# A change to a kernel

A Trainium2 kernel in Tile. Each change is traced through the code before it is run; then its result is given, and at the end why.

## The inputs

From the reference program:

~~~python
kernel_name = 'mk_early_fusion_d2_tok_img256_23ad08'
~~~

The reference program's inputs, by name, type and shape:

~~~text
x: float32 [16, 1, 336, 336]
txt: float32 [16, 128, 256]
L0_tok_conv_w: float32 [4, 1, 2, 2]
L0_tok_conv_b: float32 [4]
L0_tok_wq: float32 [256, 256]
L0_tok_bq: float32 [256]
L0_tok_wk: float32 [256, 256]
L0_tok_bk: float32 [256]
L0_tok_wv: float32 [256, 256]
L0_tok_bv: float32 [256]
L0_tok_wo: float32 [256, 256]
L0_tok_bo: float32 [256]
L0_attn_w_qkv: float32 [768, 256]
L0_attn_b_qkv: float32 [768]
L0_attn_rel_pos: float32 [8, 127]
L0_attn_w_out: float32 [256, 256]
L0_attn_b_out: float32 [256]
L0_ffn_gate_w: float32 [256, 8]
L0_ffn_gate_b: float32 [8]
L0_ffn_W1: float32 [8, 256, 512]
L0_ffn_b1: float32 [8, 512]
L0_ffn_W2: float32 [8, 512, 256]
L0_ffn_b2: float32 [8, 256]
L1_attn_Wk1: float32 [256, 256]
L1_attn_bk1: float32 [256]
L1_attn_Wk2: float32 [256, 64]
L1_attn_bk2: float32 [64]
L1_attn_Wq1: float32 [256, 256]
L1_attn_bq1: float32 [256]
L1_attn_Wq2: float32 [256, 64]
L1_attn_bq2: float32 [64]
L1_attn_Wv: float32 [256, 256]
L1_attn_bv: float32 [256]
L1_attn_ln_w: float32 [256]
L1_attn_ln_b: float32 [256]
L1_attn_Wo: float32 [256, 256]
L1_attn_bo: float32 [256]
L1_ffn_W_ih: float32 [1024, 256]
L1_ffn_W_hh: float32 [1024, 256]
L1_ffn_b_ih: float32 [1024]
L1_ffn_b_hh: float32 [1024]
L1_ffn_W_lin: float32 [2, 256]
L1_ffn_b_lin: float32 [2]
L1_ffn_fw_att: float32 [1, 256]
L1_ffn_bw_att: float32 [1, 256]
~~~

## The kernel

This version passes the check below. Parts that the changes do not touch are left out, as marked.

~~~python
from contextlib import ExitStack
import numpy as np
import concourse.bass as bass
import concourse.tile as tile
from concourse import mybir
from concourse.masks import make_identity
from concourse._compat import with_exitstack
F32 = mybir.dt.float32
BF16 = mybir.dt.bfloat16
AF = mybir.ActivationFunctionType
ALU = mybir.AluOpType
AX = mybir.AxisListType
PSUM = bass.MemoryType.PSUM
D = 256
T = 569
NIMG = 441
NH = 8
E = 8
HID = 512
EPS = 1e-5
PI_BELOW = 3.1415925
ROUND = 12582912.0
NC = 9
COLS = NC * 128
_COL_WIDTHS = [
# ... lines 26 to 29 left out
COL = {}
# ... lines 31 to 34 left out
NCOL = _n
GROUPS = [[8, 0, 1, 2, 3, 4, 5, 6, 7]]
BLOCKS = [(0, 32)] + [(32 + 64 * i, 64) for i in range(8)] + [(544, 25)]
STEPS = 8
UNITS_OF = [[(u, min(STEPS, n - u)) for u in range(0, n, STEPS)] for _, n in BLOCKS]
RUNS = []
for _j, (_, _n) in enumerate(BLOCKS):
# ... lines 42 to 45 left out
TILE = 256
REGION = [8 * 128 * len(g) + TILE for g in GROUPS]
WHOLE = [(2 * 8 * 128 * len(g) - E * TILE // 2 + TILE - 1) // TILE for g in GROUPS]
TILES = [
    w + (2 * 8 * 128 * len(g) + E * (TILE // 2 - 1)) // (TILE // 2) - 2 * w for w, g in zip(WHOLE, GROUPS)
]
WPACK = 2 * HID + 4 + 4 * D + D
ROW = {n: i * D for i, n in enumerate(["bo", "b_out"])}
NROW = 2 * D
WIDE = D + 2
KEPT = 1 + 8 * NC * 128
EDGES = [110, 220, 330]
SPANS = [(0, 110), (111, 220), (221, 330), (331, 441)]
FLOW = {n: i * D for i, n in enumerate(["l1_bv", "l1_bo"])}
# ... lines 60 to 63 left out
NFLOW = FLOW["region"] + len(GROUPS) * E
def time_of_rows():
    seq = np.zeros(COLS, np.int64)
    tok = np.zeros(COLS, np.int64)
    for c in range(8):
        seq[c * 128 : (c + 1) * 128] = np.arange(128) // 64
        tok[c * 128 : (c + 1) * 128] = 32 + 64 * c + np.arange(128) % 64
    for s in range(2):
        at = 1024 + 64 * s
        seq[at : at + 64] = s
        tok[at : at + 64] = np.concatenate([544 + np.arange(25), np.full(7, -1), np.arange(32)])
    return seq, tok
UNITS = np.arange(D).reshape(4, 2, 32).transpose(1, 0, 2).reshape(-1)
ENGINES = {
    mybir.EngineType.PE, mybir.EngineType.DVE, mybir.EngineType.Activation, mybir.EngineType.Pool
}
COLUMN = 0.00169
TURN = 0.11
HOP = 0.06
OVERLAP = {"PE": 0.0, "DVE": 0.08, "ACT": 0.1, "POOL": 0.03}
DRAIN = 0.17
TO_TILES = {None: 0.0, "all": 0.0, "32": 0.11, "64": 0.15}
FROM_TILES = {None: 0.0, "all": 0.0, "32": 0.18, "64": 0.19}
SAME_TILES = 0.3
AHEAD = 1.0
STEP = {
# ... lines 90 to 103 left out
}
def uses(engine):
    return [engine[:-1], "+"] if engine[-1] == "+" else [engine]
class Stream:
    def __init__(self, steps, chain=False):
        self.steps, self.chain = steps, chain
        self.head, self.ready, self.over, self.rank = None, 0.0, False, 0
class Order:
    def __init__(self, usual=None):
        self.usual = usual
        self.free = dict.fromkeys(("PE", "DVE", "ACT", "POOL", "+"), 0.0)
        self.events, self.ends = {}, dict.fromkeys(STEP, 0.0)
        self.now, self.table, self.tiles, self.chosen = 0.0, None, None, None
        self.spare = 0.1
        self.forks, self.held, self.freed = [], set(), {}
    def mark(self, event, after=0.0):
        self.events[event] = self.now + after
    def fork(self, steps):
        s = Stream(steps)
        s.ready, s.rank = self.now + HOP, self.current.rank
        self.forks.append(s)
    def unlock(self, name):
        self.held.discard(name)
        self.freed[name] = self.now
    def past(self, event):
        return self.events.get(event, self.now + 1) <= self.now
    def advance(self, s):
        self.now, self.current = s.ready, s
        s.head = next(s.steps, None)
        s.over = s.head is None
        self.settle(s)
    def settle(self, s):
        while s.head is not None and s.head[0] in ("at", "lock", "pause", "rank"):
# ... lines 137 to 150 left out
    def blocked(self, s):
        return s.over or s.head[0] in ("at", "lock")
    def limits(self, s):
        free, ends, first = dict(self.free), dict(self.ends), {}
        names = list(STEP)
        at = names.index(s.head)
# ... lines 157 to 174 left out
        while self.forks or not all(s.over for s in (until or streams)):
# ... lines 176 to 198 left out
                    other = kind != self.tiles if engine == "PE" else kind not in (None, self.table)
                    if other:
                        us += 1.3 if engine != "PE" else FROM_TILES[self.tiles] + TO_TILES[kind]
# ... lines 202 to 232 left out
def kernel_body(ctx: ExitStack, tc: tile.TileContext, a: dict, out: bass.AP):
    nc = tc.nc
    NB = out.shape[0]
    NP = NB // 2
    const = ctx.enter_context(tc.tile_pool(name="const", bufs=1))
    ident = const.tile([128, 128], F32, name="ident")
    make_identity(nc, ident)
    cols = const.tile([128, NCOL], F32, name="cols")
    nc.sync.dma_start(cols, a["cols"])
    flow = const.tile([128, NFLOW], F32, name="flow")
    nc.scalar.dma_start(flow, a["flow"].to_broadcast([128, NFLOW]))
    mhalf = const.tile([128, NC], F32, name="mhalf")
    nc.vector.memset(mhalf, -0.5)
    def col(name, i=0, lo=0, hi=128):
        return cols[lo:hi, COL[name] + i : COL[name] + i + 1]
    def row(name, n=D, lo=0, hi=128):
        return rows[lo:hi, ROW[name] : ROW[name] + n]
    def frow(name, n=D, at=0):
        return flow[:, FLOW[name] + at : FLOW[name] + at + n]
    first_part = ExitStack()
    hp = first_part.enter_context(tc.tile_pool(name="hp", bufs=1))
    ps = first_part.enter_context(tc.tile_pool(name="first_ps", bufs=1, space=PSUM))
    rows = hp.tile([128, NROW], F32, name="rows")
    nc.scalar.dma_start(rows, a["rows"].to_broadcast([128, NROW]))
    def load_kxn(pool, name, k, n, eng=None):
        t = pool.tile([128, k, n], F32, name=name)
        (eng or nc.sync).dma_start(t, a[name].rearrange("(k p) n -> p k n", p=128))
        return t
    def place_of(name, slot):
        return ps.tile([128, 512], F32, name=name, tag=f"first{slot}", bufs=1)
    taps = {}
    def load_taps(b):
        taps[b] = hp.tile([128, 4, 2, NIMG], F32, name=f"taps{b}", tag="taps", bufs=2)
        nc.sync.dma_start(taps[b], a["taps"][b].rearrange("p (i k t) -> p i k t", i=4, k=2))
    NG = len(GROUPS)
    dram = ctx.enter_context(tc.tile_pool(name="dram", bufs=1, space=bass.MemoryType.DRAM))
    HD = [dram.tile([128, NC, D], F32, name=f"HD{p}") for p in range(NP)]
    XS = [dram.tile([E * r + TILE, WIDE], F32, name=f"XS{g}") for g, r in enumerate(REGION)]
    YT = dram.tile([3 * KEPT + max(TILES) * TILE, D], F32, name="YT")
    route = tc.alloc_tile_pool(name="route", bufs=1, side="right")
    tiling = tc.alloc_tile_pool(name="tiling", bufs=1, side="right")
    share = route.tile([128, NP, 2, NC], F32, name="share")
    slot = route.tile([128, NP, 2, NC], F32, name="slot")
    place0 = route.tile([128, 1, E], F32, name="place0")
    before = route.tile([128, E, E], F32, name="before")
    strict = route.tile([128, 128], F32, name="strict")
    ones = route.tile([128, 128], F32, name="ones")
    between = route.tile([128, 1], F32, name="between")
    zeros = route.tile([128, TILE // 128, WIDE], F32, name="zeros")
    gw = route.tile([128, 2, E], F32, name="gw")
    def fill(g, ins):
        tc.declare_no_dep(ins.ins, group=f"fill{g}", reason="rows apart")
        tc.add_to_no_dep_group(f"fill{g}", ins.ins)
    def keep(ins):
        tc.declare_no_dep(ins.ins, group="kept rows", reason="rows apart")
        tc.add_to_no_dep_group("kept rows", ins.ins)
    first = Order()
    H, XN, LG, made = {}, {}, {}, []
    CHUNKS = [7, 0, 1, 2, 3, 4, 5, 6, 8]
    PARTS = [(p, 0, NC) for p in range(NP - 1)] + [(NP - 1, lo, hi) for lo, hi in ((0, 4), (4, 7), (7, NC))]
    WINDOWS = 4
    ROWS, XNS = 18, 4
    xns = {}
    def unit(n):
        p, i = divmod(n, NC)
        return (p, CHUNKS[i]) if p < NP - 1 else (p, i)
    def rows_of(p, c):
        while len(made) >= ROWS:
            before = ("normed", *made[len(made) - ROWS])
            if before in first.events:
                break
            yield "at", before
        made.append((p, c))
        H[p, c] = hp.tile([128, D + E + 1], F32, name=f"h{p}_{c}", tag="h", bufs=ROWS)
        return H[p, c]
# ... lines 308 to 322 left out
    def setup():
        load_taps(0)
        edges = tmp.tile([128, 4, NB, 6], F32, name="edges")
        nc.scalar.dma_start(edges, a["edges"].rearrange("p (i b x) -> p i b x", i=4, b=NB))
        ew = tmp.tile([128, 5, 6], F32, name="ew")
        nc.scalar.dma_start(ew, a["edge_w"].rearrange("p (i x) -> p i x", i=5))
        wq = load_kxn(tmp, "tok_wq", 2, D)
        wk = load_kxn(tmp, "tok_wk", 2, D)
# ... lines 331 to 337 left out
        wmask = tmp.tile([128, 64], F32, name="wmask")
# ... lines 339 to 358 left out
        part = tmp.tile([128, NB, 6], F32, name="edge_part")
# ... lines 360 to 394 left out
        for m in range(2):
            mm = place_of(f"wout_t{m}", 5)
            woutT = tmp.tile([128, 2, 128], F32, name=f"woutT{m}")
# ... lines 398 to 407 left out
        for name in ("bv", "vb", "ob"):
            every[name] = tmp.tile([128, 2, 128], F32, name=f"{name}_every")
# ... lines 410 to 423 left out
        nc.vector.tensor_copy(win_b[:, D:], mm[:, D : D + E])
    def wait_for_units(p, kind="token", units=range(7)):
        for c in units:
            yield "at", (kind, p, c)
    def features():
        for b in range(NB):
            if b > 3:
                yield from wait_for_units(b // 2 - 2)
            fT = fTs[b] = wk.tile([128, 2, NIMG], F32, name=f"fT{b}", tag="fT", bufs=4)
            src = taps.pop(b)
# ... lines 434 to 451 left out
    def projections():
        for b in range(NB):
            p, s = divmod(b, 2)
            yield "at", ("features", b)
            if p:
                yield from wait_for_units(p - 1)
            fT = fTs[b]
            for m in range(2):
# ... lines 460 to 474 left out
            V = TV[s] = wk.tile([128, 4, D], F32, name=f"tV{b}", tag=f"tV{s}", bufs=1)
# ... lines 476 to 494 left out
    def tokens(slot):
        last = NIMG - 384
        for n in range(slot, 7 * NP, 2):
# ... lines 498 to 501 left out
            for m in range(2):
                yield "PE", 0.76, "64"
# ... lines 504 to 508 left out
            top = wk.tile([128, 1], F32, name=f"ttop{n}", tag=f"ttop{slot}", bufs=1)
            yield "DVE", 0.61
            nc.vector.tensor_reduce(top, sc[:, :NIMG], AX.X, ALU.max, negate=True)
            P = wk.tile([128, NIMG], F32, name=f"tP{n}", tag=f"tP{slot}", bufs=1)
            share_ = wk.tile([128, 1], F32, name=f"tsum{n}", tag=f"tsum{slot}", bufs=1)
# ... lines 514 to 522 left out
            PT = wk.tile([128, 4, 128], F32, name=f"tPT{n}", tag=f"tPT{slot}", bufs=1)
            yield "ACT", 0.5
            nc.scalar.copy(PT[:, :3, :], pt[:, :3, :])
            yield "ACT", 0.28
            nc.scalar.copy(PT[:last, 3, :], pt[:last, 3, :])
            mm = place_of(f"tav{n}", 4 + slot)[:, :D]
            for t in range(4):
                m = min(128, NIMG - 128 * t)
                yield "PE", 0.44, "64"
# ... lines 532 to 543 left out
            for q, i in to:
# ... lines 545 to 547 left out
                )
            first.mark(("token", p, c))
    def norm(h, to, name, slot):
        st = wk.tile([128, 6], F32, name=f"{name}_st", tag=f"st{slot}", bufs=1)
        yield "DVE", 0.43
        nc.vector.bn_stats(st, h[:, :D])
        mv = wk.tile([128, 2], F32, name=f"{name}_mv", tag=f"mv{slot}", bufs=1)
        yield "DVE", 0.18
        nc.vector.bn_aggr(mv, st)
        rstd = wk.tile([128, 1], F32, name=f"{name}_rstd", tag=f"rstd{slot}", bufs=1)
        yield "POOL", 0.85 if name[0] == "r" else 1.28
        over = mv[:, 1:2]
        nc.gpsimd.tensor_scalar(over, over, EPS, None, ALU.add)
        nc.gpsimd.tensor_tensor(rstd, over, mhalf[:, :1], ALU.pow)
        if name[0] == "w":
            nc.gpsimd.tensor_tensor(h[:, D + E :], over, half, ALU.pow)
        yield "DVE+", 0.5
        nc.vector.tensor_scalar(to, h[:, :D], mv[:, 0:1], rstd, ALU.subtract, ALU.mult)
        return rstd
    def norms():
        for n in range(NC * NP):
            p, c = unit(n)
            if n >= XNS:
                yield "at", ("turned", *unit(n - XNS))
            yield "at", ("token", p, min(c, 6)) if c != 7 else ("text", p)
            xn = xns[p, c] = wk.tile([128, D], F32, name=f"wxn{p}_{c}", tag="wxn", bufs=XNS)
            yield from norm(H[p, c], xn, f"w{p}_{c}", "w")
            first.mark(("columns", p, c))
    def sent_rows(p, c, h, slot):
        if p not in XN:
            if p > 1:
                yield "at", ("sent", p - 2)
            if p not in XN:
                LG[p] = wk.tile([128, NC, E], F32, name=f"LG{p}", tag="LG", bufs=2)
                XN[p] = xnp.tile([128, NC, WIDE], F32, name=f"XN{p}", tag="XN", bufs=2)
                yield "POOL", 0.2
                nc.gpsimd.tensor_copy(XN[p][:, :, D], cols[:, COL["row"] + NC * p : COL["row"] + NC * (p + 1)])
        rstd = yield from norm(h, XN[p][:, c, :D], f"r{p}_{c}", slot)
        yield "DVE", 0.19
        nc.vector.scalar_tensor_tensor(
            LG[p][:, c, :], h[:, D : D + E], rstd, frow("gate_b", E), ALU.mult, ALU.add
        )
        first.mark(("normed", p, c))
    def half_of_keys(u, kb, qk, rows, engine):
        for r in rows:
            own = slice(32 * r, 32 * r + 32)
            yield engine, 0.4
            (nc.scalar.copy if engine == "ACT" else nc.vector.tensor_copy)(
                kb[own, :, :, r, :], qk[own, 1].rearrange("p m (w x) -> p m w x", w=2)
            )
        first.mark(("keys", u, engine))
    def windows(slot):
        kb, vb = KB[slot], VB[slot]
        for n in range(slot, NC * NP, WINDOWS):
# ... lines 602 to 609 left out
            xT = wk.tile([128, 2, 128], F32, name=f"wxT{u}", tag=f"wxT{slot}", bufs=1)
# ... lines 611 to 614 left out
            for m in range(2):
                for j in range(2):
                    for k in range(2):
                        yield "PE", 0.25
# ... lines 619 to 622 left out
            q = wk.tile([128, 2, 128], F32, name=f"wq{u}", tag=f"wq{slot}", bufs=1)
# ... lines 624 to 640 left out
            S = wk.tile([128, NH, 64], F32, name=f"wS{u}", tag=f"wS{slot}", bufs=1)
# ... lines 642 to 656 left out
            for k in range(2):
                yield "PE", 0.06, "64"
# ... lines 659 to 663 left out
            top = wk.tile([128, NH], F32, name=f"wtop{u}", tag=f"wtop{slot}", bufs=1)
            yield "DVE", 0.68
            nc.vector.tensor_reduce(top, S, AX.X, ALU.max)
            yield "DVE", 0.2
# ... lines 668 to 670 left out
            for odd in range(2):
                own = slice(64 * odd, 64 * odd + 64)
                yield "ACT", 0.4
                nc.scalar.copy(
                    vb[own, :, :, odd, :], v[own].rearrange("p w (g d) -> p w g d", g=4)
                )
            yield "POOL+", 1.06
            nc.gpsimd.tensor_tensor(S, S, top.unsqueeze(2).to_broadcast([128, NH, 64]), ALU.subtract)
            yield "ACT", 0.63
            nc.scalar.activation(S, S, AF.Exp)
            rs = wk.tile([128, NH], F32, name=f"wrs{u}", tag=f"wrs{slot}", bufs=1)
# ... lines 682 to 693 left out
            PT = wk.tile([128, 4, 128], F32, name=f"wPT{u}", tag=f"wPT{slot}", bufs=1)
# ... lines 695 to 707 left out
            AT = wk.tile([128, 2, 128], F32, name=f"wAT{u}", tag=f"wAT{slot}", bufs=1)
# ... lines 709 to 720 left out
    def routing():
        for p, lo, hi in PARTS:
# ... lines 723 to 726 left out
            red = wk.tile([128, n], F32, name=f"red{u}", tag="red", bufs=1)
# ... lines 728 to 739 left out
            gt = wk.tile([128, n, E, E], F32, name=f"gt{u}", tag="gt", bufs=1)
            eq = wk.tile([128, n, E, E], F32, name=f"eq{u}", tag="eq", bufs=1)
# ... lines 742 to 751 left out
            rank = wk.tile([128, n, E], F32, name=f"rank{u}", tag="rank", bufs=1)
            yield "DVE", 0.75
            nc.vector.tensor_reduce(rank, gt, AX.X, ALU.add)
            picked = wk.tile([128, 2, n, E], F32, name=f"picked{u}", tag="picked", bufs=1)
            one, two = picked[:, 0], picked[:, 1]
            both = wk.tile([128, n, E], F32, name=f"both{u}", tag="both", bufs=1)
# ... lines 758 to 761 left out
            ahead = wk.tile([128, n + 1, E], F32, name=f"ahead{u}", tag="ahead", bufs=1)
# ... lines 763 to 774 left out
            place = wk.tile([128, n, E], F32, name=f"place{u}", tag="place", bufs=1)
# ... lines 776 to 781 left out
            part = wk.tile([128, 2, n, E], F32, name=f"part{u}", tag="part", bufs=1)
# ... lines 783 to 796 left out
            at = wk.tile([128, 2, n], mybir.dt.int32, name=f"at{u}", tag="at", bufs=3)
# ... lines 798 to 800 left out
    def send(p, lo, hi, at):
        for c in range(lo, hi):
            for i in range(2):
                yield "POOL", 1.27
                fill(0, nc.gpsimd.indirect_dma_start(
                    out=XS[0],
                    out_offset=bass.IndirectOffsetOnAxis(ap=at[:, i, c - lo : c - lo + 1], axis=0),
                    in_=XN[p][:, c, :], in_offset=None,
                ))
                nc.gpsimd.memset(between, 0.0)
        if hi == NC:
            first.mark(("sent", p))
    with tc.manual_schedule(engines=ENGINES):
        wqkv = hp.tile([128, 2, 3 * D], F32, name="wqkv")
        wout = hp.tile([128, 2, D + E], F32, name="wout")
        rel = hp.tile([128, NH, 64], F32, name="rel")
        relm = hp.tile([128, NH, 64], F32, name="relm")
        QK = hp.tile([128, 2, D], F32, name="QK")
        VO = hp.tile([128, 2, D], F32, name="VO")
        qb = hp.tile([128, 2], F32, name="qb")
        tok_b = hp.tile([128, D], F32, name="tok_b")
        win_b = hp.tile([128, D + E], F32, name="win_b")
        half = hp.tile([128, 1], F32, name="half")
        mixed = hp.tile([128, NB, 2, len(EDGES)], F32, name="mixed")
        QT = [hp.tile([128, 2, 448], F32, name=f"tQ{s}") for s in range(2)]
        KB = [hp.tile([128, 2, 2, 4, 64], F32, name=f"KB{i}") for i in range(WINDOWS)]
        VB = [hp.tile([128, 2, 4, 2, 32], F32, name=f"VB{i}") for i in range(WINDOWS)]
        fTs, TV = {}, [None, None]
        with tc.tile_pool(name="tok_w", bufs=1) as tmp:
            setup()
        wk = first_part.enter_context(tc.tile_pool(name="first", bufs=1))
        xnp = tc.alloc_tile_pool(name="sent", bufs=1, side="right")
# ... lines 833 to 838 left out
    HB = [dram.tile([128, D], F32, name=f"HB{p}") for p in range(NP)]
    HF = [dram.tile([NB, n, D], F32, name=f"HF{j}") for j, (_, n) in enumerate(BLOCKS)]
    XCD = [dram.tile([8, NB, n, 96], F32, name=f"XCD{j}") for j, (_, n) in enumerate(BLOCKS)]
    XO_AT = [NB * (BLOCKS[0][1] + 4 * at) * 64 for at, _ in BLOCKS]
    XOD = dram.tile([XO_AT[-1] + 4 * NB * BLOCKS[-1][1] * 64], F32, name="XOD")
    def own_part(block):
        n = BLOCKS[block][1]
        v = XOD[XO_AT[block] : XO_AT[block] + 4 * NB * n * 64]
        return v.rearrange("(q b t x) -> q b t x", q=4, b=NB, x=64)
    def own_and_ahead(j, u, n):
        row = BLOCKS[j][1] * 64
        v = XOD[XO_AT[j] - NB * row + 64 * u :]
        return bass.AP(v.tensor, v.offset, [[NB * row, 4], [row, 2 * NB], [1, n * 64]])
    PHD = dram.tile([128, 2, NP * 128], F32, name="PHD")
    VD = dram.tile([128, NP, D], F32, name="VD")
    PD = dram.tile([128, sum(map(len, UNITS_OF)), D], F32, name="PD")
    ls = ctx.enter_context(tc.tile_pool(name="lstm", bufs=1))
    ps = ctx.enter_context(tc.tile_pool(name="flow_ps", bufs=1, space=PSUM))
    Whh = ls.tile([128, 2, 4 * D], F32, name="W_hh")
    wl = ls.tile([128, 2, 128], F32, name="wl")
    lin = ls.tile([128, 2, 2], F32, name="lin")
    shut = ls.tile([128, 1], F32, name="shut")
    weights = ls.tile([128, 3, 2], F32, name="weights")
    begins = {n: ls.tile([128, NB * (n + 1)], F32, name=f"begins{n}") for n in {n for _, _, n in RUNS}}
    XC = [ls.tile([128, STEPS, 96], F32, name=f"xc{i}") for i in range(2)]
    XO = [ls.tile([128, STEPS, 64], F32, name=f"xo{i}") for i in range(2)]
    nil = ls.tile([128, 96], BF16, name="nil")
    GC = ps.tile([128, 512], F32, name="gates")
    GO = ps.tile([128, 512], F32, name="out_gate")
    XS_OF = [ls.tile([128, 2, 2 * STEPS, 2 * NB], F32, name=f"X{i}") for i in range(4)]
    one3 = ls.tile([128, 128], BF16, name="one3")
    lstm_b = ls.tile([128, 4 * D], F32, name="lstm_b")
    bias3 = {n: ls.tile([128, 2, D], BF16, name=f"{n}3") for n in ("l1_bv", "l1_bo")}
    bg = ExitStack()
    l1w = bg.enter_context(tc.tile_pool(name="l1w", bufs=1))
    Wih = l1w.tile([128, 2, 4 * D], F32, name="W_ih")
    l1 = {n: l1w.tile([128, 2, D], F32, name=n) for n in ("Wk1", "Wq1", "Wv", "Wo")}
    l1["W2"] = l1w.tile([128, 2, 2, 64], F32, name="W2")
    masks = l1w.tile([128, 2, 128], F32, name="masks")
    none = l1w.tile([128, 1], F32, name="none")
    S = [l1w.tile([128, 2, 2, D], F32, name=f"S{p}") for p in range(0, NP, 2)]
    def cell_columns(w):
        return w.rearrange("p (i r) -> p i r", i=2)[:, :, :384].rearrange("p i (a x) -> p i a x", a=4)
    def out_columns(w):
        return w.rearrange("p (i r) -> p i r", i=2)[:, :, 384:]
    def prepare(mo):
        yield "at", ("tile", 0, 1)
        def kxn(n):
            return a[n].rearrange("(k p) n -> p k n", p=128)
        lb = S[0].rearrange("p i k d -> p (i k d)")
        nc.sync.dma_start(lin, kxn("W_lin"))
        for t, of in ((lstm_b, 0), (lb, 1)):
# ... lines 891 to 898 left out
        yield "at", ("tile", 0, 12)
# ... lines 900 to 910 left out
        for i, of, by in ((0, weights[:, 0, :], 0.5), (1, by_unit[1], -0.5), (2, by_unit[1], 0.5)):
# ... lines 912 to 934 left out
        for n, t in bias3.items():
# ... lines 936 to 938 left out
            pieces = mo.tile([1, 3, D], BF16, name=n + "_pieces", tag="pieces", bufs=1)
# ... lines 940 to 955 left out
    def product(out, lhsT, rhs, start, stop):
        for m in range(0, out.shape[0], 32):
            own = slice(m, min(m + 32, out.shape[0]))
            nc.tensor.matmul(out[own], lhsT[:, own], rhs, start=start, stop=stop)
    def bank(name, slot):
        return ps.tile([128, 512], F32, name=name, tag=f"bank{slot}", bufs=1)
    plan = Order(usual="32")
    def experts(g, mo, slots):
        NT, whole, most = TILES[g], WHOLE[g], E * REGION[g]
        bounded = "counts are bounded by the number of rows"
        behind = tiling.tile([128, E], mybir.dt.int32, name=f"behind{g}", tag="behind", bufs=1)
        nc.vector.tensor_copy(behind, place0[:, g, :])
        _, at = nc.values_load_multi_w_load_instructions(
            behind[0:1, :], engines=[mybir.EngineType.Activation], min_val=0, max_val=most - TILE,
            skip_runtime_bounds_check_because=bounded,
        )
        between_ = tiling.tile([128, E], F32, name=f"between{g}", tag="between", bufs=1)
# ... lines 973 to 977 left out
        count = tiling.tile([128, E], F32, name=f"count{g}", tag="count", bufs=1)
# ... lines 979 to 981 left out
        warm = tiling.tile([128, 1], F32, name=f"warm{g}", tag="warm", bufs=1)
        nc.scalar.activation(warm, count[:, :1], AF.Gelu)
        plan.table = "gelu"
        half = TILE // 2
        halves = tiling.tile([128, E], F32, name=f"halves{g}", tag="halves", bufs=1)
        need = tiling.tile([128, E], F32, name=f"need{g}", tag="need", bufs=1)
        for to, x, by, off in (
            (halves, count, 1.0 / half, 0.5 - 0.5 / half), (need, halves, 0.5, -0.25)
        ):
# ... lines 991 to 993 left out
        end = tiling.tile([128, E + 1], F32, name=f"end{g}", tag="end", bufs=1)
        nc.vector.memset(end[:, 0:1], 0.0)
        nc.vector.tensor_tensor_scan(end[:, 1:], ones[:, :E], need, 0.0, ALU.mult, ALU.add)
        past = tiling.tile([128, NT, E], F32, name=f"past{g}", tag="past", bufs=1)
        expert = tiling.tile([128, NT], F32, name=f"expert{g}", tag="expert", bufs=1)
        first = tiling.tile([128, NT], F32, name=f"first{g}", tag="first", bufs=1)
        where = tiling.tile([128, 2, NT], mybir.dt.int32, name=f"where{g}", tag="where", bufs=1)
# ... lines 1001 to 1021 left out
        used = tiling.tile([128, E + 1], F32, name=f"used{g}", tag="used", bufs=1)
        begin = tiling.tile([128, E + 1], F32, name=f"begin{g}", tag="begin", bufs=1)
        left = tiling.tile([128, E], F32, name=f"left{g}", tag="left", bufs=1)
# ... lines 1025 to 1047 left out
        spare = tiling.tile([128, 2, NT], F32, name=f"spare{g}", tag="spare", bufs=1)
# ... lines 1049 to 1052 left out
        def planned(i, lo, hi, top):
            return nc.values_load_multi_w_load_instructions(
                where[0:1, i, lo:hi], engines=[mybir.EngineType.SP], min_val=0, max_val=top,
                skip_runtime_bounds_check_because=bounded,
            )[1]
        loaded, bufs = [], slots + 1
        def rows_in(j):
            return 2 if j < whole else 1
# ... lines 1061 to 1064 left out
        def weights(j, e=None):
            e = planned(1, j, j + 1, E - 1)[0] if e is None else e
            w = mo.tile([128, WPACK], F32, name=f"w{g}_{j}", tag="w", bufs=bufs)
            nc.sync.dma_start(w, a["wpack"][bass.ds(e, 1)].rearrange("e p n -> (e p) n"))
            return w
        def load(n, w=None):
            j = order[n]
            at = planned(0, j, j + 1, most)[0]
            xs = mo.tile([128, 2, WIDE], F32, name=f"xs{g}_{j}", tag="xs", bufs=bufs)
            n = rows_in(j)
            nc.sync.dma_start(
                xs[:, :n, :], XS[g][bass.ds(at, 128 * n), :].rearrange("(i p) d -> p i d", p=128)
            )
            loaded.append((xs, weights(j) if w is None else w))
# ... lines 1079 to 1081 left out
        def back_to_rows(j, ys, to):
            for i in range(rows_in(j)):
                yield "POOL", 1.27
                keep(nc.gpsimd.indirect_dma_start(
                    out=YT, out_offset=bass.IndirectOffsetOnAxis(ap=to[:, i : i + 1], axis=0),
                    in_=ys[:, i, :], in_offset=None,
                ))
                nc.gpsimd.memset(between, 0.0)
        def tiles(slot):
            for at, j in list(enumerate(order))[slot::slots]:
# ... lines 1092 to 1116 left out
                xT = mo.tile([128, 2, TILE], F32, name=f"xt{g}_{j}", tag=f"xt{slot}", bufs=1)
                xT = xT[:, :, : 128 * n]
                nc.vector.tensor_copy(xT, tr[:, :, : 128 * n])
                second = mo.tile([128, 2], F32, name=f"second{g}_{j}", tag=f"second{slot}", bufs=1)
# ... lines 1121 to 1125 left out
                to = mo.tile([128, 2], mybir.dt.int32, name=f"to{g}_{j}", tag=f"rows{slot}", bufs=2)
                yield "DVE", 0.2
                nc.vector.tensor_tensor(second[:, :n], second[:, :n], xs[:, :n, D], ALU.add)
                apart = mo.tile([128, 2], F32, name=f"apart{g}_{j}", tag=f"apart{slot}", bufs=1)
# ... lines 1130 to 1135 left out
                hT = mo.tile([128, 4, TILE], F32, name=f"hT{g}_{j}", tag=f"hT{slot}", bufs=1)
# ... lines 1137 to 1161 left out
                ys = mo.tile([128, 2, D], F32, name=f"ys{g}_{j}", tag=f"ys{slot}", bufs=2)
# ... lines 1163 to 1168 left out
    def copy(to, src, scale=None, bias=None):
        if plan.chosen == "DVE":
            if scale is None:
                nc.vector.tensor_copy(to, src)
            else:
                nc.vector.tensor_scalar(to, src, scale, bias, ALU.mult, ALU.add)
        elif scale is None:
            nc.scalar.copy(to, src)
        else:
            nc.scalar.activation(to, src, AF.Identity, scale=scale, bias=bias)
    last_kept, last_state = {}, {}
    def stats(src, name, slot, scale=None):
        n = src.shape[1]
        mv = wk.tile([128, 2, 2], F32, name=name + "_mv", tag=f"mv{slot}", bufs=1)
        st = wk.tile([128, 2, 6], F32, name=name + "_st", tag=f"st{slot}", bufs=1)
# ... lines 1184 to 1189 left out
        rstd = wk.tile([128, 2], F32, name=name + "_rstd", tag=f"rstd{slot}", bufs=1)
# ... lines 1191 to 1200 left out
    def norm(src, mv, rstd, name, slot):
        xn = wk.tile([128, 2, D], F32, name=name, tag=f"xn{slot}")
        if name[0] == "r":
            less = wk.tile([128, 2], F32, name=name + "_less", tag=f"less{slot}", bufs=1)
            yield "DVE", 0.17
            nc.vector.scalar_tensor_tensor(
                less, mv[:, :, 0], -1.0, rstd, ALU.mult, ALU.mult
            )
            for c in range(src.shape[1]):
                yield "DVE/ACT", 0.54, 0.46
                copy(xn[:, c, :], src[:, c, :], rstd[:, c : c + 1], less[:, c : c + 1])
            return xn
        for c in range(src.shape[1]):
            yield "DVE+", 0.42
            nc.vector.tensor_scalar(
                xn[:, c, :], src[:, c, :], mv[:, c, 0:1], rstd[:, c : c + 1],
                ALU.subtract, ALU.mult,
            )
        return xn
    def turn(xn, name, slot, n=2):
        tr = bank(name, slot)[:, : 256 * n].rearrange("p (k n) -> p k n", k=2)
        for c in range(n):
            for k in range(2):
                yield "PE", TURN, "all"
                nc.tensor.transpose(
                    tr[:, k, c * 128 : (c + 1) * 128], xn[:, c, k * 128 : (k + 1) * 128], ident
                )
        return tr
    def front(p, c, n, at, slot):
        u = f"{p}_{c}"
        both = slice(at, at + 2)
        if slot in last_kept:
            yield "at", last_kept[slot]
        last_kept[slot] = ("kept", p, c)
        h = wk.tile([128, 2, D], F32, name=f"fh{u}", tag=f"fh{slot}")
# ... lines 1236 to 1238 left out
        for j in range(2):
            y = wk.tile([128, 2, D], F32, name=f"yg{u}_{j}", tag=f"yg{slot}_{j}")
# ... lines 1241 to 1254 left out
        mv, rstd = yield from stats(h, f"f{u}", slot)
        xn = yield from norm(h, mv, rstd, f"fxn{u}", slot)
        tr = yield from turn(xn, f"ftr{u}", slot)
        xT = wk.tile([128, 2, 256], F32, name=f"fxT{u}", tag=f"xT{slot}")
# ... lines 1259 to 1261 left out
        for name in ("k", "q"):
            e = bank(f"e{name}{u}", slot).rearrange("p (k n) -> p k n", k=2)
            g[name] = wk.tile([128, 2, 256], F32, name=f"g{name}{u}", tag=f"g{name}{slot}")
# ... lines 1265 to 1294 left out
        y = wk.tile([128, 2, 256], F32, name=f"fy{u}", tag=f"xn{slot}")
# ... lines 1296 to 1317 left out
    def kept(p, c, at, slot, hb, h, mv, rstd):
        more = wk.tile([128, 2, 2], F32, name=f"more{p}_{c}", tag=f"more{slot}")
# ... lines 1320 to 1334 left out
    def add_to_state(p, c, u, slot, S2, kT, V, at):
        for s in range(2):
            if c == 8:
                own = wk.tile([128, 2, D], F32, name=f"own{u}_{s}", tag=f"own{slot}")
# ... lines 1339 to 1356 left out
    def back(p, c, batch, at, slot, late=False):
# ... lines 1358 to 1372 left out
        w = wk.tile([128, 2, 128], F32, name=f"w{u}", tag=f"w{slot}")
# ... lines 1374 to 1395 left out
        if c8:
            h = wk.tile([128, n, D], F32, name=f"bh{u}", tag=f"bh{slot}")
# ... lines 1398 to 1419 left out
        mv, rstd = yield from stats(r, f"r{u}", slot, col("isq", c))
        xn = yield from norm(r, mv, rstd, f"rxn{u}", slot)
        tr = yield from turn(xn, f"rtr{u}", slot)
        nT = wk.tile([128, 2, 128 * n], F32, name=f"nT{u}", tag=f"nT{slot}")
# ... lines 1424 to 1442 left out
        else:
            h = wk.tile([128, n, D], F32, name=f"bh{u}", tag=f"bh{slot}")
# ... lines 1445 to 1455 left out
        mv, rstd = yield from stats(h, f"d{u}", slot)
        xn = yield from norm(h, mv, rstd, f"dxn{u}", slot)
        tr = yield from turn(xn, f"dtr{u}", slot, n)
        xT = wk.tile([128, 2, 128 * n], F32, name=f"dxT{u}", tag=f"xT{slot}")
        yield "DVE/ACT", 0.35 * n, 0.3 * n
        copy(xT, tr)
        for i in range(2 * n):
# ... lines 1463 to 1472 left out
            xp = wk.tile([128, 512], F32, name=f"xp{u}_{i}", tag=f"xp{slot}", bufs=2)
# ... lines 1474 to 1488 left out
    BATCHES = [(c, p0, late) for c, late in [(8, False)] + [(c, False) for c in range(8)] + [(8, True)]
               for p0 in (0, 4)]
    batches = {}
    def batch_of(n):
        if n not in batches:
            batches[n] = (
                wk.tile([128, 2, 512], F32, name=f"PHI{n}", tag="PHI", bufs=2),
                wk.tile([128, 4, D], F32, name=f"V{n}", tag="V", bufs=2),
                wk.tile([128, 4, D], F32, name=f"hb{n}", tag="hb", bufs=2),
            )
        return batches[n]
    def fronts(slot):
        for n, (c, p0, late) in enumerate(BATCHES):
# ... lines 1502 to 1518 left out
    def backs(slot):
        for n, (c, p0, late) in enumerate(BATCHES):
            if late:
                for other in range(2):
                    yield "at", ("back", n - 2, other)
                if n not in batches:
                    PHI, V, _ = batch_of(n)
# ... lines 1526 to 1533 left out
    UNITS_ALL = [(j, u, n) for j, units in enumerate(UNITS_OF) for u, n in units]
    hidden = {}
    tail = {"stored": 0, "at": 0}
    run_of = {(j, u): r for r, (j, u, _) in enumerate(RUNS)}
    sums = {}
    def steps():
        act = ls.tile([128, 4 * 32], F32, name="act_init", tag="act", bufs=3)
        nc.vector.memset(act[:, 96:], 0.0)
        before, begun, loaded, read = None, {}, set(), {}
        def load(k):
            j, u, n = UNITS_ALL[k]
            loaded.add(k)
            nc.sync.dma_start(
                XC[k % 2][:, :n, :], XCD[j][:, :, u : u + n, :].rearrange("a b t x -> (a b) t x")
            )
            nc.sync.dma_start(
                XO[k % 2][:, :n, :].rearrange("p t x -> p (t x)"), own_and_ahead(j, u, n)
            )
            plan.mark(("loaded", k), 4.0)
        def clear(g, n, last):
            for q in range(4):
                nc.tensor.matmul(
                    g[32 * q : 32 * q + 32, :n], nil[:, :32], nil[:, :n], start=True, stop=last
                )
        def begin(k, t):
            yield "input"
            begun[k, t] = nc.scalar.copy(GC[:, :96], XC[k % 2][:, t, :])
            ordered_by_products(begun[k, t], read.pop(0, None))
        def begin_out(k, t):
            yield "out input"
            begun[k, t, 1] = nc.scalar.copy(GO[:, :64], XO[k % 2][:, t, :])
            ordered_by_products(begun[k, t, 1], read.pop(1, None))
        def ordered_by_products(ins, other):
            if other is not None and before is not None:
                tc.declare_no_dep(
                    ins.ins, other.ins, reason="a product between them waits for the first"
                )
            return ins
        def ready(k):
            n = 2 * UNITS_ALL[k][0]
            return [("back", n + i, slot) for i in range(2) for slot in range(2)]
        for k, (j, u, n) in enumerate(UNITS_ALL):
# ... lines 1576 to 1589 left out
            X = hidden[r][:, :, u - RUNS[r][1] :, :]
            for t in range(n):
# ... lines 1592 to 1630 left out
                to = ls.tile([128, 64], F32, name=f"to{at}", tag="to", bufs=3)
# ... lines 1632 to 1638 left out
                ab = ls.tile([128, 2, 32], F32, name=f"ab{at}", tag="ab", bufs=2)
# ... lines 1640 to 1644 left out
                act = ls.tile([128, 4 * 32], F32, name=f"act{at}", tag="act", bufs=3)
# ... lines 1646 to 1649 left out
                cT = ls.tile([128, 2 * NB], F32, name=f"cT{at}", tag="cT", bufs=2)
# ... lines 1651 to 1657 left out
                th = ls.tile([128, 2, NB], F32, name=f"th{at}", tag="th", bufs=2)
# ... lines 1659 to 1662 left out
                toT = ls.tile([128, 2, 2 * NB], F32, name=f"toT{at}", tag="toT", bufs=2)
# ... lines 1664 to 1675 left out
    def sums_of(r, j, u, n, X):
        m, units = NB * min(n, STEPS), -(-n // STEPS)
        hf = ls.tile([128, 2, D], F32, name=f"hf{r}", tag="hf", bufs=3)
        nc.sync.dma_start(hf[:m, :units, :].rearrange("p i d -> p (i d)"), by_rows(HF[j], u, n))
        logit = ps.tile([128, 512], F32, name=f"fin{r}", tag="fin", bufs=1)
# ... lines 1681 to 1687 left out
        w = ls.tile([128, 2, NB, n + 1], F32, name=f"w{r}", tag="w2", bufs=1)
        yield "ACT", 0.2
        if r:
            m_, before = sums[r - 1]
            nc.scalar.copy(w[:, :, :, 0], before[:, :, :, m_])
        else:
            nc.scalar.activation(w[:, :, :, 0], X[:, :, 0, :], AF.Identity, scale=0.0)
# ... lines 1695 to 1700 left out
        before = ls.tile([128, 2, NB, n + 1], F32, name=f"sum{r}", tag="sum", bufs=2)
        sums[r] = n, before
        for k in range(2):
            yield "DVE+", 0.1 + 0.0025 * NB * (n + 1)
            nc.vector.tensor_tensor_scan(
                before[:, k].rearrange("p b t -> p (b t)"), begins[n],
                w[:, k].rearrange("p b t -> p (b t)"), 0.0, ALU.mult, ALU.add,
            )
        y = ls.tile([128, 2, NB, n], F32, name=f"y{r}", tag="y", bufs=1)
        for k in range(2):
            yield "DVE+", 0.14 + 0.0022 * NB * n
            nc.vector.scalar_tensor_tensor(
                y[:, k], before[:, k, :, :n], weights[:, 0, k : k + 1],
                X[:, k].rearrange("p t b -> p b t"), ALU.mult, ALU.add,
            )
# ... lines 1716 to 1719 left out
        turned = ps.tile([128, 512], F32, name=f"turned{r}", tag="fin", bufs=1)
        turned = turned.rearrange("p (i k x) -> p i k x", i=2, k=2)
        for i in range(units):
            for k in range(2):
                yield "PE", TURN, "all"
                nc.tensor.transpose(
                    turned[:m, i, k, :],
                    y[:, k].rearrange("p b (t i) -> p i (b t)", i=units)[:, i, :], ident,
                )
        yield "DVE", 0.69 if units > 1 else 0.42
        o = hf[:, :units, :]
        if "O" in tail:
            o = tail["O"][:, tail["at"] : tail["at"] + units, :]
        for i in range(units):
            nc.vector.tensor_tensor(
                by_q(o[:m, i, :]), turned[:m, i].rearrange("p k (q x) -> p q k x", q=4),
                by_q(hf[:m, i, :]), ALU.add,
            )
        if "O" not in tail:
            nc.sync.dma_start(PD[:, tail["at"] : tail["at"] + units, :], o)
            tail["stored"] += units
        tail["at"] += units
    def by_rows(v, u, n):
        v = v[:, u : u + n, :]
        return v if n <= STEPS else v.rearrange("b (t i) d -> b t (i d)", i=n // STEPS)
    def by_q(v):
        return v.rearrange("p (q k x) -> p q k x", q=4, k=2)
    def all_sums():
        for r, (j, u, n) in enumerate(RUNS):
            yield "at", ("steps", r)
            yield from sums_of(r, j, u, n, hidden.pop(r)[:, :, :, NB:])
            plan.mark(("sums", r))
    with tc.manual_schedule(engines=ENGINES):
        mo = tc.alloc_tile_pool(name="moe", bufs=1)
# ... lines 1754 to 1757 left out
        wk = bg.enter_context(tc.tile_pool(name="pha", bufs=1))
        for i in (2, 3):
            keys_of[i] = [
                wk.tile([128, 2, 128], F32, name=f"kT{i}_{s}", tag=f"kT{i}_{s}") for s in range(2)
# ... lines 1762 to 1766 left out
        op = ctx.enter_context(tc.tile_pool(name="out", bufs=1))
        tail["O"] = op.tile([128, sum(map(len, UNITS_OF)), D], F32, name="O")
# ... lines 1769 to 1773 left out
    all_rows = op.tile([128, 2, NB, STEPS], F32, name="all_rows")
# ... lines 1775 to 1779 left out
    last = ps.tile([128, 512], F32, name="last", tag="fin", bufs=1)
    last = last.rearrange("p (i k x) -> p i k x", i=2, k=2)
# ... lines 1782 to 1785 left out
    T1 = op.tile([128, D], F32, name="T1")
    nc.vector.tensor_copy(by_q(T1), last[:, 0].rearrange("p k (q x) -> p q k x", q=4))
    O, at, done = tail["O"], 0, 0
    for r, (j, u, n) in enumerate(RUNS):
        units, t0 = -(-n // STEPS), BLOCKS[j][0] + u
        if n == 1:
            nc.vector.tensor_copy(by_q(T1[:NB]), last[:NB, 1].rearrange("p k (q x) -> p q k x", q=4))
            nc.vector.tensor_tensor(O[:NB, at, :], O[:NB, at, :], T1[:NB], ALU.add)
        elif at == done:
            done = min(at + (2 if at < 4 else 4 if at < 16 else 8), sum(-(-n // STEPS) for _, _, n in RUNS if n > 1))
            nc.vector.tensor_tensor(
                O[:, at:done, :], O[:, at:done, :],
                T1.unsqueeze(1).to_broadcast([128, done - at, D]), ALU.add,
            )
        (nc.sync, nc.scalar)[r % 2].dma_start(
            by_rows(out, t0, n),
            O[: NB * min(n, STEPS), at : at + units, :].rearrange("p i d -> p (i d)"),
        )
        at += units
def layouts(i):
    f = {k: np.asarray(v) for k, v in i.items()}
# ... lines 1807 to 1821 left out
    at = np.arange(64)[:, None] - np.arange(64)[None, :] + 63
    a["rel"] = f["L0_attn_rel_pos"][:, at].transpose(1, 0, 2)
    a["gate_w"] = f["L0_ffn_gate_w"]
    def chunks(w):
        return w.reshape(E, -1, 128, w.shape[2]).transpose(0, 2, 1, 3).reshape(E, 128, -1)
# ... lines 1827 to 1832 left out
    def gates(w):
        w = w.reshape(4, 4, 2, 32, -1)
        cell = w[:3].transpose(1, 2, 0, 3, 4).reshape(2, 384, -1)
        return np.concatenate([cell, w[3].reshape(2, 128, -1)], 1).reshape(4 * D, -1)
# ... lines 1837 to 1842 left out
    def put(name, v):
        cols[:, COL[name] : COL[name] + v.shape[1]] = v
    def split(v):
        return v.reshape(-1, 128).T
    def every(v):
        return np.repeat(v.reshape(1, -1), 128, 0)
# ... lines 1849 to 1859 left out
    half = np.arange(128) % 64 // 16
# ... lines 1861 to 1865 left out
    half = np.arange(128) % 64
# ... lines 1867 to 1888 left out
def kernel(**inputs):
# ... lines 1890 to 1894 left out
    args = {
        n[3:]: nc.dram_tensor(n, v.shape, mybir.dt.from_np(v.dtype), kind="ExternalInput").ap()
        for n, v in arrays.items()
    }
    out = nc.dram_tensor("out_0", (nb, T, D), F32, kind="ExternalOutput").ap()
# ... lines 1900 to 1904 left out
~~~

## The check

Each version is built for the chip and then run in the instruction-level simulator with its race detector on. The run must end, and the outputs must be finite and agree with the reference within bounds. A version can fail by a data race, a semaphore race, a deadlock, NaN or inf, wrong values, a read of memory that it has not written, or a refusal by the build. The simulator fills memory that was never written with NaN and refuses most reads of bytes that still belong to an earlier tile. Tile gives a tile its slot at its first write; tiles of one tag take their slots in the order in which the code first writes them, while other ready work may be reordered; a deadlock over slots is found when the kernel is built.

## Change 1, to the kernel above

~~~diff
--- before.py
+++ after.py
@@ -500,7 +500,7 @@
                 yield "at", ("values", 2 * p + s)
             sc = place_of(f"tsc{n}", 4 + slot)
             for m in range(2):
-                yield "PE", 0.76, "64"
+                yield "PE", 0.745, "64"
                 for s in range(2):
                     nc.tensor.matmul(
                         sc[64 * s : 64 * s + 64, :NIMG], QT[s][:, m, 64 * c : 64 * c + 64],
@@ -528,7 +528,7 @@
             mm = place_of(f"tav{n}", 4 + slot)[:, :D]
             for t in range(4):
                 m = min(128, NIMG - 128 * t)
-                yield "PE", 0.44, "64"
+                yield "PE", 0.46, "64"
                 for s in range(2):
                     nc.tensor.matmul(
                         mm[64 * s : 64 * s + 64, :], PT[:m, t, 64 * s : 64 * s + 64],
@@ -551,19 +551,22 @@
         st = wk.tile([128, 6], F32, name=f"{name}_st", tag=f"st{slot}", bufs=1)
         yield "DVE", 0.43
         nc.vector.bn_stats(st, h[:, :D])
-        mv = wk.tile([128, 2], F32, name=f"{name}_mv", tag=f"mv{slot}", bufs=1)
+        mv = wk.tile([128, 2], F32, name=f"{name}_mv", tag=f"mv{slot}", bufs=3 if slot == "w" else 1)
         yield "DVE", 0.18
         nc.vector.bn_aggr(mv, st)
         rstd = wk.tile([128, 1], F32, name=f"{name}_rstd", tag=f"rstd{slot}", bufs=1)
-        yield "POOL", 0.85 if name[0] == "r" else 1.28
+        yield "POOL", 0.9
         over = mv[:, 1:2]
         nc.gpsimd.tensor_scalar(over, over, EPS, None, ALU.add)
         nc.gpsimd.tensor_tensor(rstd, over, mhalf[:, :1], ALU.pow)
         if name[0] == "w":
-            nc.gpsimd.tensor_tensor(h[:, D + E :], over, half, ALU.pow)
-        yield "DVE+", 0.5
+            first.fork(deviation(h, over))
+        yield "DVE+", 0.46
         nc.vector.tensor_scalar(to, h[:, :D], mv[:, 0:1], rstd, ALU.subtract, ALU.mult)
         return rstd
+    def deviation(h, over):
+        yield "POOL", 0.6
+        nc.gpsimd.tensor_tensor(h[:, D + E :], over, half, ALU.pow)
     def norms():
         for n in range(NC * NP):
             p, c = unit(n)
@@ -583,7 +586,7 @@
                 yield "POOL", 0.2
                 nc.gpsimd.tensor_copy(XN[p][:, :, D], cols[:, COL["row"] + NC * p : COL["row"] + NC * (p + 1)])
         rstd = yield from norm(h, XN[p][:, c, :D], f"r{p}_{c}", slot)
-        yield "DVE", 0.19
+        yield "DVE", 0.25
         nc.vector.scalar_tensor_tensor(
             LG[p][:, c, :], h[:, D : D + E], rstd, frow("gate_b", E), ALU.mult, ALU.add
         )
@@ -591,7 +594,7 @@
     def half_of_keys(u, kb, qk, rows, engine):
         for r in rows:
             own = slice(32 * r, 32 * r + 32)
-            yield engine, 0.4
+            yield engine, 0.46 if engine == "ACT" else 0.53
             (nc.scalar.copy if engine == "ACT" else nc.vector.tensor_copy)(
                 kb[own, :, :, r, :], qk[own, 1].rearrange("p m (w x) -> p m w x", w=2)
             )
@@ -615,7 +618,7 @@
             for m in range(2):
                 for j in range(2):
                     for k in range(2):
-                        yield "PE", 0.25
+                        yield "PE", 0.225
                         nc.tensor.matmul(
                             qk[:, j, m, :], wqkv[:, k, D * j + 128 * m : D * j + 128 * m + 128],
                             xT[:, k, :], start=(k == 0), stop=(k == 1),
@@ -655,7 +658,7 @@
                             start=(k == 0), stop=(k == 1),
                         )
             for k in range(2):
-                yield "PE", 0.06, "64"
+                yield "PE", 0.087, "64"
                 for w in range(2):
                     own = slice(64 * w, 64 * w + 64)
                     nc.tensor.matmul(
@@ -664,13 +667,13 @@
             top = wk.tile([128, NH], F32, name=f"wtop{u}", tag=f"wtop{slot}", bufs=1)
             yield "DVE", 0.68
             nc.vector.tensor_reduce(top, S, AX.X, ALU.max)
-            yield "DVE", 0.2
+            yield "DVE", 0.22
             nc.vector.scalar_tensor_tensor(
                 h[:, D : D + E], vg[:, D : D + E], h[:, D + E :], win_b[:, D:], ALU.mult, ALU.add
             )
             for odd in range(2):
                 own = slice(64 * odd, 64 * odd + 64)
-                yield "ACT", 0.4
+                yield "ACT", 0.47
                 nc.scalar.copy(
                     vb[own, :, :, odd, :], v[own].rearrange("p w (g d) -> p w g d", g=4)
                 )
@@ -1535,7 +1538,7 @@
     hidden = {}
     tail = {"stored": 0, "at": 0}
     run_of = {(j, u): r for r, (j, u, _) in enumerate(RUNS)}
-    sums = {}
+    sums, waiting, LATE = {}, [], 3
     def steps():
         act = ls.tile([128, 4 * 32], F32, name="act_init", tag="act", bufs=3)
         nc.vector.memset(act[:, 96:], 0.0)
@@ -1685,7 +1688,13 @@
                 logit.rearrange("p (t b) -> p t b", b=NB), wl[:, k, :], X[:, k],
                 start=(k == 0), stop=(k == 1),
             )
-        w = ls.tile([128, 2, NB, n + 1], F32, name=f"w{r}", tag="w2", bufs=1)
+        late = r >= len(RUNS) - LATE
+        if late:
+            w = op.tile([128, 2, NB, n + 1], F32, name=f"w{r}")
+            before_ = op.tile([128, 2, NB, n + 1], F32, name=f"sum{r}")
+        else:
+            w = ls.tile([128, 2, NB, n + 1], F32, name=f"w{r}", tag="w2", bufs=1)
+            before_ = ls.tile([128, 2, NB, n + 1], F32, name=f"sum{r}", tag="sum", bufs=2)
         yield "ACT", 0.2
         if r:
             m_, before = sums[r - 1]
@@ -1698,7 +1707,7 @@
                 w[:, k, :, 1:].rearrange("p b t -> p t b"),
                 logit.rearrange("p (t b) -> p t b", b=NB), shut, X[:, k], ALU.is_gt, ALU.mult,
             )
-        before = ls.tile([128, 2, NB, n + 1], F32, name=f"sum{r}", tag="sum", bufs=2)
+        before = before_
         sums[r] = n, before
         for k in range(2):
             yield "DVE+", 0.1 + 0.0025 * NB * (n + 1)
@@ -1706,6 +1715,14 @@
                 before[:, k].rearrange("p b t -> p (b t)"), begins[n],
                 w[:, k].rearrange("p b t -> p (b t)"), 0.0, ALU.mult, ALU.add,
             )
+        at = tail["at"]
+        tail["at"] += units
+        finish = rows_of_sums(r, n, m, units, at, hf, w, before, X)
+        if late:
+            waiting.append(finish)
+        else:
+            yield from finish
+    def rows_of_sums(r, n, m, units, at, hf, w, before, X):
         y = ls.tile([128, 2, NB, n], F32, name=f"y{r}", tag="y", bufs=1)
         for k in range(2):
             yield "DVE+", 0.14 + 0.0022 * NB * n
@@ -1729,16 +1746,15 @@
         yield "DVE", 0.69 if units > 1 else 0.42
         o = hf[:, :units, :]
         if "O" in tail:
-            o = tail["O"][:, tail["at"] : tail["at"] + units, :]
+            o = tail["O"][:, at : at + units, :]
         for i in range(units):
             nc.vector.tensor_tensor(
                 by_q(o[:m, i, :]), turned[:m, i].rearrange("p k (q x) -> p q k x", q=4),
                 by_q(hf[:m, i, :]), ALU.add,
             )
         if "O" not in tail:
-            nc.sync.dma_start(PD[:, tail["at"] : tail["at"] + units, :], o)
+            nc.sync.dma_start(PD[:, at : at + units, :], o)
             tail["stored"] += units
-        tail["at"] += units
     def by_rows(v, u, n):
         v = v[:, u : u + n, :]
         return v if n <= STEPS else v.rearrange("b (t i) d -> b t (i d)", i=n // STEPS)
@@ -1789,14 +1805,20 @@
     for r, (j, u, n) in enumerate(RUNS):
         units, t0 = -(-n // STEPS), BLOCKS[j][0] + u
         if n == 1:
-            nc.vector.tensor_copy(by_q(T1[:NB]), last[:NB, 1].rearrange("p k (q x) -> p q k x", q=4))
-            nc.vector.tensor_tensor(O[:NB, at, :], O[:NB, at, :], T1[:NB], ALU.add)
+            nc.vector.tensor_tensor(O[:NB, at, :], O[:NB, at, :], T2[:NB], ALU.add)
         elif at == done:
             done = min(at + (2 if at < 4 else 4 if at < 16 else 8), sum(-(-n // STEPS) for _, _, n in RUNS if n > 1))
             nc.vector.tensor_tensor(
                 O[:, at:done, :], O[:, at:done, :],
                 T1.unsqueeze(1).to_broadcast([128, done - at, D]), ALU.add,
             )
+        if at >= 8 and waiting:
+            T2 = op.tile([128, D], F32, name="T2")
+            nc.vector.tensor_copy(by_q(T2[:NB]), last[:NB, 1].rearrange("p k (q x) -> p q k x", q=4))
+            for finish in waiting:
+                for _ in finish:
+                    pass
+            waiting.clear()
         (nc.sync, nc.scalar)[r % 2].dma_start(
             by_rows(out, t0, n),
             O[: NB * min(n, STEPS), at : at + units, :].rearrange("p i d -> p (i d)"),
~~~

### Trace

1. The hunks, in order.
- Lines 503, 531: cost numbers of two "PE" yields in `tokens`; only the emission order moves.
- `norm`: tag `mvw` goes to `bufs=3`; the `pow` that writes `h[:, D + E :]` leaves the body and becomes `first.fork(deviation(h, over))`; two costs change.
- Lines 589, 597, 621, 661, 670, 676: costs only, in `sent_rows`, `half_of_keys`, `windows`.
- Line 1541: new names `waiting`, `LATE = 3`.
- `sums_of`: for the last three runs `w` and `before_` come from pool `op`, untagged; the `sum` tile is created earlier.
- `sums_of` is cut after the scan; `rows_of_sums` holds the rest (tags `y`, `fin`, reads of `hf`, `X`, `w`, `before`, writes of `O`); late runs are parked in `waiting`.
- `tail["at"]` is advanced before the tail and passed as `at`.
- Output loop: `T2` replaces `T1[:NB]` for `n == 1`; the parked generators are drained at the first `at >= 8`.

2. The forked `deviation`. It writes `h[:, D + E :]`, and the changed "DVE", 0.22 step in `windows` reads it as a per-partition scalar. Tile draws dependencies from the order in which instructions are traced, so the write has to be traced before the read. The fork is ready at `self.now + HOP` and asks 0.6 of POOL. The reader first needs the 0.46 normalise, the `("columns", p, c)` mark, eight PE steps of 0.225, the score products and a 0.68 reduce. No event ties the two; the margin is over 3 units of modelled time, and the picking rule in `run` is left out. This is a possible fault, made unlikely by the margin.

3. Slots of `mvw`. `over` is a view of `mv`, now read later than before. With `bufs=3`, unit n+3 needs the slot of unit n. If `deviation` n were traced after the `bn_aggr` of n+3, that DVE write would wait on a later POOL read. Two whole norms (0.43 + 0.18 + 0.9 + 0.46 each, about 3.9) and parts of two others lie between, so the fork has room. On POOL its neighbours are the `tensor_scalar` adding `EPS` to `over` and the `rstd` pow; the read of `over` is a tracked read-after-write, and Tile emits the wait. All operands are in SBUF, which GpSimd can reach.

4. The runs. `UNITS_OF` gives 4 units for block 0, 8 for each of 8 blocks, and (8, 8, 8, 1) for the 25 rows of the last: 72 units. `hf` is `[128, 2, D]`, so a run holds at most 2 units. The lines that build `RUNS` are left out. The `n == 1` branch and the sum over `n > 1` indicate that the 1-row unit is its own last run, at = 71, and that the `n > 1` total is 71. The late runs then cover the last units, at most five of them, from at = 67 on.

5. Is `op` defined when the late branch runs? `op` is entered at line 1767 inside the schedule block, and lines 1769 to 1773, which are left out, come after it. `tail["O"]` is tested in the same generators, so the schedule is run in two parts. The last three of some 37 or more runs fall in the second part if the split is early; the split is not printed. Otherwise the build would raise on an unbound name. Their shapes differ under distinct names `w{r}`, `sum{r}`; the growth is a few KiB beside the 72 KiB of `O`, and the total cannot be formed.

6. `hf` slots. Tag `hf` has `bufs=3`. Call the late runs R-3, R-2, R-1. `hf{R-3}` takes the slot of R-6, `hf{R-2}` that of R-5, `hf{R-1}` that of R-4. All three earlier runs are finished in the stream by `yield from finish`. Three parked tiles fit three slots exactly, with no fourth request after them.

7. `sum` and `w2`. Late runs no longer use those tags. Run R-3 copies `before[:, :, :, m_]` from `sums[R-4]`, a tile of tag `sum` that no later tile displaces. In the body, `before` is rebound to the previous run's tile and then `before = before_` restores it ahead of the scan. The early `tile()` call takes no slot until the scan writes. This closes.

8. `X`. `hidden.pop(r)` comes from `XS_OF`, four fixed tiles; the assignment is left out. With a ring of four, run r's tile is rewritten by run r+4, and no such run exists for the last three. A column carried ahead into the next tile touches R-4's tile at most, a run that is not parked.

9. Tag `fin`, one PSUM slot. Order of first writes after the change: `fin{R-3}`, `fin{R-2}`, `fin{R-1}`, `last`, then `turned{R-3}`, `turned{R-2}`, `turned{R-1}`. Each `fin{r}` is read by the `is_gt` step before the next. Can `turned{R-3}` take the slot? `last` must be released, so all its readers must run earlier. They are `nc.vector.tensor_copy(by_q(T1), last[:, 0]...)` and the new copy into `T2`, placed above `for finish in waiting`. The old read of `last[:NB, 1]` at `n == 1` is removed. No cycle forms. What feeds `last` (lines 1775 to 1785) is left out; `all_rows` precedes it, and the printed lines show no use of `y` or `O` there.

10. The output loop against the drain. With `done` starting at 0: at 0 adds 0:2, at 2 adds 2:4, at 4 adds 4:8, at 8 adds 8:12, provided run starts fall on these values. At at = 8 the add of 8:12 is traced, then `T2` is written and the three tails write `O[:m, at + i, :]` for units from 67 up. Later adds go 12:16, 16:24, …, 56:64, 64:71. The add covering the late units is traced after the drain, so it reads finished rows. `T2` is a local bound at at = 8 and read at at = 71. The tails see `"O" in tail` true, so no `PD` store runs and `tail["stored"]` is unaffected.

11. Values of `at`. Before, `tail["at"]` was read after the transposes and advanced at the end; `all_sums` is serial, so reading it earlier gives the same number for each run. For `n == 1`, the tail writes `O[:NB, 71, :]` and the add reads `[:NB]` only; `T2[:NB]` is fully written by its copy. `T1` keeps its values throughout, as nothing overwrites it now.

12. The tails run outside `tc.manual_schedule`, so the scheduler orders them. Tag `y` (one slot) and `fin` are first written in code order R-3, R-2, R-1. Each `y` is read by the transposes into the matching `turned`, which the DVE add releases. The chain is acyclic. `ls`, `ps` and `op` are held by `ctx` and stay open. Marks made by `plan` inside the left-out lines 1716 to 1719 cannot be checked.

13. Weighing. No fault is certain on the printed lines. Possible ones, in the order met: a build refusal from space or from `op` being unbound (step 5); a slot deadlock from the changed emission order (steps 1, 3); a read of `h[:, D + E :]` traced before its write (step 2); left-out code after the schedule reading a late unit of `O` (step 9). The riskiest new access is the reuse of the `fin` bank by `turned{r}` after `last`, closed by the `T2` copy standing above the drain. The forecast is a pass.

Verdict before the run: it passes the check (chance of passing: 71 in 100).

### Result

The version passed the check. It also gave the right result on a Trainium2 chip.

## Why change 1 passed

A near version deadlocked:

~~~text
DeadlockException: Deadlock detected!
Tile y35_56642 (needed by I-56643, InstTensorScalarPtr from kernel.py::1729) is waiting for a slot of tag 'y' of pool 'lstm' (bufs=1); all of that tag's slots are held by y34_56630.
Tile turned34_56635 (needed by I-56636, InstMatmult from kernel.py::1742) is waiting for a slot of tag 'fin' of pool 'flow_ps' (bufs=1); all of that tag's slots are held by last_56615.
If the tiles on a line above must be live at the same time, raise bufs= for their tag or give some of them another tag.
  line 1921, in kernel: with tile.TileContext(nc) as tc:
~~~

From that version to this one:

~~~diff
--- before.py
+++ after.py
@@ -1806,6 +1806,5 @@
         units, t0 = -(-n // STEPS), BLOCKS[j][0] + u
         if n == 1:
-            nc.vector.tensor_copy(by_q(T1[:NB]), last[:NB, 1].rearrange("p k (q x) -> p q k x", q=4))
-            nc.vector.tensor_tensor(O[:NB, at, :], O[:NB, at, :], T1[:NB], ALU.add)
+            nc.vector.tensor_tensor(O[:NB, at, :], O[:NB, at, :], T2[:NB], ALU.add)
         elif at == done:
             done = min(at + (2 if at < 4 else 4 if at < 16 else 8), sum(-(-n // STEPS) for _, _, n in RUNS if n > 1))
@@ -1815,4 +1814,6 @@
             )
         if at >= 8 and waiting:
+            T2 = op.tile([128, D], F32, name="T2")
+            nc.vector.tensor_copy(by_q(T2[:NB]), last[:NB, 1].rearrange("p k (q x) -> p q k x", q=4))
             for finish in waiting:
                 for _ in finish:
~~~

The tightest place is tag `fin`, one PSUM slot (`bufs=1`) shared by `fin{r}`, `last` and `turned{r}`. The change parks three `rows_of_sums` tails, so their `turned{r}` tiles are first written after `last`. The deciding rule comes from the code and the message: a tile takes a one-slot tag only after every reader of the holder has run.

In the starting kernel all `turned{r}` were written before `last`, so the read of `last[:NB, 1]` at `n == 1` blocked nothing. The near version kept that read, `nc.vector.tensor_copy(by_q(T1[:NB]), last[:NB, 1]...)`, after the drain. It overwrites `T1`, so it waits for every add that broadcasts `T1`, including the last one, over `O[:, 64:71, :]`, which covers units that the parked runs write. The first of those units come from `turned34`, which needs `fin`, which `last` holds until that copy runs. The message names this: `turned34_56635` waits on `fin` held by `last_56615`. `y35_56642` waits only as a consequence, since the transposes that release `y34_56630` are stuck. Tile found it while building, so no program resulted.

This version copies `last[:NB, 1]` into a fresh `T2` above `for finish in waiting`, and `n == 1` reads `T2[:NB]`. Both printed readers of `last` depend on no parked tail, so `fin` is freed.

The trace in hindsight. Step 9 decided it: both readers of `last` stand above the drain. The counts hold: 4 + 64 + 4 = 72 units, at most five late units from 67, adds ending at 64:71. Step 9 omitted why `T2` must be a new tile: a write into `T1` above the drain would spoil the rows that the later broadcast adds read, and one left at `n == 1` waits on those adds. Steps 2, 4, 5, 8, 9 and 12 rested on left-out lines; "some 37 or more runs" is fixed at 37 by the message, where run 34 is the first parked run. The parked runs are then the three of the last block, units 68 to 71, so the 67 of steps 4 and 10 is only a bound. The pass settles `op` being bound, space, slot order, and the `h[:, D + E :]` write being traced before its read.

To carry over. When work that writes a tile of a `bufs=1` tag is deferred past another tile of that tag, list every reader of the holding tile and check that none waits, directly or through an overwritten destination, on the deferred work's output.
